# A change to a kernel

A Trainium2 kernel in raw Bass. Each change is traced through the code before it is run; then its result is given, and at the end why.

## The inputs

From the reference program:

~~~python
kernel_name = 'mk_adj_ffn_d2_adj_r2_cae2d3'
~~~

The reference program's inputs, by name, type and shape:

~~~text
x: float32 [8, 1024, 128]
adj: int32 [8, 1024, 1024]
L0_gnn_W: float32 [256, 128]
L0_gnn_b: float32 [128]
L0_ffn_router_w: float32 [32, 128]
L0_ffn_router_b: float32 [32]
L0_ffn_W1: float32 [32, 128, 32]
L0_ffn_b1: float32 [32, 32]
L0_ffn_W2: float32 [32, 32, 128]
L0_ffn_b2: float32 [32, 128]
L1_gnn_a_rel: float32 [5, 128]
L1_gnn_t_rel: float32 [5, 64]
L1_gnn_time_w: float32 [64]
L1_ffn_hl_w: float32 [4, 32, 128]
L1_ffn_hl_b: float32 [4, 32]
L1_ffn_wq: float32 [4, 4, 32, 32]
L1_ffn_wk: float32 [4, 32, 32]
L1_ffn_wv: float32 [4, 32, 32]
L1_ffn_gate_w: float32 [4, 4, 128]
L1_ffn_gate_b: float32 [4, 4]
L1_ffn_ln_g: float32 [32]
L1_ffn_ln_b: float32 [32]
L1_ffn_fc1_w: float32 [32, 32]
L1_ffn_fc1_b: float32 [32]
L1_ffn_fc2_w: float32 [32, 32]
L1_ffn_fc2_b: float32 [32]
L1_ffn_fnorm_g: float32 [32]
L1_ffn_fnorm_b: float32 [32]
L1_ffn_fgate_w: float32 [4, 128]
~~~

## The kernel

This version passes the check below. Parts that the changes do not touch are left out, as marked.

~~~python
from contextlib import ExitStack
import concourse.bass as bass
from concourse import mybir
F32 = mybir.dt.float32
F32R = mybir.dt.float32r
BF16 = mybir.dt.bfloat16
F16 = mybir.dt.float16
I32 = mybir.dt.int32
U32 = mybir.dt.uint32
ALU = mybir.AluOpType
ACT = mybir.ActivationFunctionType
AX = mybir.AxisListType
P = 128
B, N, C = 8, 1024, 128
T = N // P
# ... lines 16 to 20 left out
HALF = (12, 13)
E_MOE, H_MOE = 32, 32
NH, D, NE = 4, 32, 4
HC = E_MOE * H_MOE // P
NREL, TENC = 5, 64
NEG = -9000000000000000.0
BIG = 1.0e30
LOW = -3.0e38
EPS = 1e-5
EPS_FFN = 1e-8
SCALE = float(D) ** 0.5
SLOPE = 0.2
RSQRT_MAGIC = float(0x5F3759DF)
PAIRS = NE * NH // 2
HALF_N = N // 2
# ... lines 36 to 58 left out
def maps_jobs(slot):
# ... lines 60 to 72 left out
    for c in range(2):
        q, r = divmod(k - OT_AT[c], STEPS)
        if r == 0 and 0 <= q < PAIRS:
            jobs.append(("oT", q, c))
    for e in range(NE):
        if slot == MASK_AT(e) + 3:
            jobs += [("gT", e, c) for c in range(2)]
        if slot == MASK_AT(e) + 5:
            jobs.append(("gate", e))
    if s == Q_AT and p % 2 == 0 and p // 2 + 1 < NE:
# ... lines 83 to 89 stand in the diff
        for c in range(2):
            u.append((reader, (name, c), w_rd))
    def norm(which):
        for m in range(LN_UNITS):
            u.append(("dve", ("ln", which, m), 1.2 if m in (0, 1, LN_UNITS - 1) else 0.4))
# ... lines 95 to 107 left out
    for half in range(2):
        for c in range(HC):
            u.append(("pe", ("h", half, c), 1.1))
            if c >= 1:
                u.append(("act", ("h", half, c - 1), 0.1))
        u.append(("act", ("h", half, HC - 1), 0.6))
        for t in range(HT):
# ... lines 115 to 120 stand in the diff
        if 0 <= i - 2 < T:
            both_at = i - 2
            for c in range(2):
                u.append(("pe", ("pT", both_at, c), 0.5))
            for c in range(2):
                u.append(("act", ("pT", both_at, c), 0.6))
# ... lines 127 to 147 left out
def search_units():
    u = []
    for t in range(T + 1):
        if t < T:
            if t == 0:
# ... lines 153 to 159 stand in the diff
            u.append(("dve", ("idx", t), 0.4))
        if t >= 1:
# ... lines 162 to 167 stand in the diff
    if slot < len(PROJECTIONS):
        return ROOM_PROJECTIONS
    return ROOM_MAXES if slot < HEAD else 1.0 if slot < HEAD + ALL else ROOM_DRAIN
def lay(units, begin, end):
# ... lines 172 to 196 left out
MAPS_NO, MAPS_TAKEN = count_jobs([n for s in range(SLOTS_ALL) for n in maps_jobs(s)])
FIRST_NO, FIRST_TAKEN = count_jobs(dict.fromkeys(ring_job(n) for s in FIRST for e, n in s if e == "pe"))
MAPS_BUFS, FIRST_BUFS = 3, 2
# ... lines 200 to 208 left out
def build(nc, a, out):
    with ExitStack() as ctx:
        def sb(name, shape, dt=F32):
            return ctx.enter_context(nc.sbuf_tensor(name, shape, dt))
        def wb(name, shape, dt=F32):
            return work.enter_context(nc.sbuf_tensor(name, shape, dt))
# ... lines 215 to 220 stand in the diff
            return ap[bass.ds(start, n), :].rearrange("(t p) c -> p t c", p=P)
        ident = sb("ident", [P, P])
        identb = sb("identb", [P, P], BF16)
        ones = sb("ones", [1, P])
# ... lines 225 to 229 left out
        w_gnn = sb("w_gnn", [P, 2, C])
        b_gnn = sb("b_gnn", [1, C])
        w_route = sb("w_route", [P, E_MOE])
        b_route = sb("b_route", [1, E_MOE])
        w1 = sb("w1", [P, HC * P])
        b1 = sb("b1", [P, HC])
# ... lines 236 to 244 stand in the diff
        wq = sb("wq", [P, NE, P])
        wk = sb("wk", [P, P])
        wv = sb("wv", [P, P])
        w_gate = sb("w_gate", [P, NE, NH * NE])
# ... lines 249 to 262 left out
        adj_t = [wb(f"adj{i}", [P, N], I32) for i in range(2)]
        pri = [wb(f"pri{i}", [P, N], F16) for i in range(2)]
        top = wb("top", [P, T, 32])
        idx = wb("idx", [P, T, SLOTS], U32)
        feats = [wb(f"feats{i}", [P, HALF[i], C]) for i in range(2)]
# ... lines 268 to 274 stand in the diff
        lots = wb("lots", [1, 2])
        group_above = wb("group_above", [1, 6])
        group_slots = wb("group_slots", [1, 6])
        xn = wb("xn", [P, T, C])
        x1 = wb("x1", [P, T, C])
        xT = wb("xT", [P, N])
# ... lines 281 to 286 left out
        stats = wb("stats", [P, T, 6])
        mv = wb("mv", [P, T, 2])
        nv = wb("nv", [P, T * NH])
        ry = wb("ry", [P, T * NH])
        ra = wb("ra", [P, T * NH])
        rm2 = wb("rm2", [P, T, 2])
        rmax = wb("rmax", [P, T])
        rsum = wb("rsum", [P, T])
        rinv = wb("rinv", [P, T])
        adj2 = [wb(f"adj2_{i}", [P, N], I32) for i in range(2)]
# ... lines 297 to 299 left out
        scratch = wb("scratch", [P, 4, N])
        hid = scratch[:, :, :].rearrange("p n s -> p (n s)").rearrange("p (c s) -> p c s", c=HC)
        zt = [scratch[:, i, :] for i in range(2)]
# ... lines 303 to 318 left out
        gT = wb("gT", [P, N])
# ... lines 320 to 325 left out
        ring_m = [work.enter_context(nc.psum_tensor(f"ring_m{i}", [P, HALF_N], F32)) for i in range(MAPS_BUFS)]
        ring_f = [work.enter_context(nc.psum_tensor(f"ring_f{i}", [P, HALF_N], F32)) for i in range(FIRST_BUFS)]
# ... lines 328 to 330 left out
        def sem(name):
            s = ctx.enter_context(nc.semaphore(name))
            sems.append(s)
            return s
        w_in = sem("w_in")
        consts = sem("consts")
        act_step = sem("act_step")
        vec_m = sem("vec_m")
        vec_f = sem("vec_f")
        vec_s = sem("vec_s")
# ... lines 341 to 346 stand in the diff
        x_in = sem("x_in")
        m_ready = sem("m_ready")
        m_act = sem("m_act")
        m_vec = sem("m_vec")
# ... lines 351 to 353 left out
        xn_ready = sem("xn_ready")
        v_done = sem("v_done")
        oh_read = sem("oh_read")
        adj2_in = [sem(f"adj2_in{i}") for i in range(2)]
        edge_done = sem("edge_done")
        z_time = sem("z_time")
        z_leaky = sem("z_leaky")
        z_exp = sem("z_exp")
# ... lines 362 to 373 left out
        stored = sem("stored")
# ... lines 375 to 379 left out
        def first_taken(eng, name):
            eng.wait_ge(f_act if reader(name) == "act" else f_vec, FIRST_TAKEN[name])
        main_sems = list(sems)
        def clear(group=main_sems):
            nc.all_engine_barrier()
            nc.sync.sem_clear(range(group[0].num, group[0].num + len(group)))
            nc.all_engine_barrier()
        def chain(eng, signal):
            count = [0]
            def step(ins):
                count[0] += 1
                ins.then_inc(signal, 1)
                eng.wait_ge(signal, count[0])
            return step
# ... lines 394 to 402 left out
        def rsqrt(step, y, v, t, eps):
            step(nc.vector.tensor_scalar(v, v, eps, None, ALU.add))
            step(nc.vector.tensor_scalar(t.bitcast(I32), v.bitcast(I32), 1, None, ALU.logical_shift_right))
            step(nc.vector.tensor_scalar(y.bitcast(I32), t.bitcast(I32), -1.0, RSQRT_MAGIC, ALU.mult, ALU.add))
            step(nc.vector.tensor_scalar(v, v, -0.5, None, ALU.mult))
            for _ in range(3):
# ... lines 409 to 415 stand in the diff
                for dst, src in (
                    (w_gnn[:, :, :], a["L0_gnn_W"].rearrange("(k p) o -> p k o", p=P)),
                    (b_gnn[:, :], a["L0_gnn_b"]), (w_route[:, :], a["L0_ffn_router_w"]), (b_route[:, :], a["L0_ffn_router_b"]),
# ... lines 419 to 425 stand in the diff
                    (b_gate[:, :], a["L1_ffn_gate_b"].broadcast_to([P, NH * NE])),
                    (ln_g[:, :], a["L1_ffn_ln_g"].broadcast_to([P, D])), (ln_b[:, :], a["L1_ffn_ln_b"].broadcast_to([P, D])),
                    (fn_g[:, :], a["L1_ffn_fnorm_g"].broadcast_to([P, D])),
                    (fn_b[:, :], a["L1_ffn_fnorm_b"].broadcast_to([P, D])),
                    (w_fgate[:, :], a["L1_ffn_fgate_w"]),
                ):
                    sp.dma_start(dst, src).then_inc(w_in, 16)
                    loads.append(dst)
                sp.wait_ge(consts, 1)
                for n in range(NH):
# ... lines 436 to 442 left out
                    ):
                        sp.dma_start(dst, src).then_inc(w_in, 16)
# ... lines 445 to 447 left out
            def _(pool):
# ... lines 449 to 461 left out
                nc.gpsimd.iota(iota_e[:, :], [[1, E_MOE]], base=0, channel_multiplier=0,
                               allow_small_or_imprecise_dtypes=True).then_inc(consts, 1)
                pool.wait_ge(consts, 2)
# ... lines 465 to 471 left out
                nc.gpsimd.affine_select(out=spread[:, :, :], in_=spread[:, :, :], compare_op=ALU.not_equal, fill=BIG,
                                        base=0, pattern=[[-1, E_MOE], [0, H_MOE]], channel_multiplier=1).then_inc(consts, 1)
                pool.wait_ge(consts, 3)
            @block.vector
            def _(dve):
                step = chain(dve, vec_m)
                step(nc.vector.memset(ks[96:P, :, :].bitcast(F32), 0.0))
                step(nc.vector.memset(ks[96:98, :, :].bitcast(F32), 1.0))
                step(nc.vector.memset(group_above[:, :], float(SLOTS)))
                step(nc.vector.memset(group_slots[:, :], 0.0))
# ... lines 482 to 506 stand in the diff
            def _(dve):
                nc.vector.memset(zt[0][0:B, 0:C], 0.0).then_inc(v_done, 1)
            @block.sync
            def _(sp):
                sp.wait_ge(v_done, 1)
                sp.dma_start(table.rearrange("(b r) c -> b r c", b=B)[:, N, :], zt[0][0:B, 0:C]).then_inc(table_st, 16)
                sp.wait_ge(table_st, 16)
        clear()
        with nc.Fori(0, B // TABLE_GROUP) as group:
            with nc.Block() as block:
# ... lines 517 to 523 left out
                def _(sp):
                    for i in range(TABLE_GROUP):
                        sp.dma_start(raw[i], rows(x_d, group * (TABLE_GROUP * N) + i * N)).then_inc(raw_in[i], 16)
                    for i in range(TABLE_GROUP):
                        sp.wait_ge(v_done, i + 1)
                        sp.dma_start(rows(table, group * (TABLE_GROUP * TROWS) + i * TROWS), scaled[i]).then_inc(table_st, 16)
                    sp.wait_ge(table_st, 16 * TABLE_GROUP)
                @block.vector
                def _(dve):
                    step = chain(dve, vec_m)
                    for i in range(TABLE_GROUP):
                        dve.wait_ge(raw_in[i], 16)
                        for t in range(T):
                            last = nc.vector.bn_stats(many_stats[:, i * T + t, :], raw[i][:, t, :])
                    step(last)
                    for t in range(tiles):
                        last = nc.vector.bn_aggr(many_mv[:, t, :], many_stats[:, t, :])
                    step(last)
                    step(nc.vector.tensor_copy(nv[:, 0:tiles], many_mv[:, :, 1]))
                    rsqrt(step, ry[:, 0:tiles], nv[:, 0:tiles], ra[:, 0:tiles], EPS)
                    for i in range(TABLE_GROUP):
                        for t in range(T):
                            last = nc.vector.tensor_scalar(scaled[i][:, t, :], raw[i][:, t, :], many_mv[:, i * T + t, 0:1],
                                                           ry[:, i * T + t:i * T + t + 1], ALU.subtract, ALU.mult)
                        last.then_inc(v_done, 1)
            clear()
        def half_tiles(c):
            return range(HT * c, HT * (c + 1))
        def bank(c):
            return slice(c * HALF_N, (c + 1) * HALF_N)
        def cols(t):
            return slice(t * P, (t + 1) * P)
# ... lines 556 to 567 left out
        def body(maps, first, search, mixing):
            with nc.Block() as block:
# ... lines 570 to 577 left out
                def _(sp):
# ... lines 579 to 586 left out
                    for slot in range(SLOTS_ALL):
                        if mixing is not None and slot == MIX_STORE:
                            sp.wait_ge(mix_v, MIXED)
                            sp.dma_start(rows(mixed_d, mixing * N), mix).then_inc(mix_stored, 16)
                        for job in maps_jobs(slot - 1) if maps is not None and slot else []:
# ... lines 592 to 598 left out
                            if job == ("sxN", 1):
                                maps_taken(sp, job)
                                sp.dma_start(rows(sx_d, maps * N), sxn[:, :, :, :].rearrange("p t n d -> p t (n d)")).then_inc(stored, 16)
                        for kind, name in units(slot, "sp"):
                            if name[0] == "x":
                                if maps is not None:
                                    sp.wait_ge(x3_stored, 16)
                                sp.dma_start(x1[:, :, :], rows(x_d, first * N)).then_inc(x_in, 16)
                                if maps is not None:
                                    sp.wait_ge(m_ready, MAPS_NO[("x3T", 1)] + 1)
                                sp.dma_start(xn[:, :, :], rows(table, first * TROWS)).then_inc(x_in, 16)
                            if name[0] == "adj2":
                                i = name[1]
                                if i >= 2:
                                    sp.wait_ge(edge_done, i - 1)
# ... lines 614 to 632 stand in the diff
                        h = int(first_slot >= HALF[0])
                        for slot in range(first_slot, first_slot + slots):
                            nc.gpsimd.indirect_dma_start(feats[h][:, slot - h * HALF[0], :], None, table[:, :],
                                                         bass.IndirectOffsetOnAxis(ap=idx[:, t, slot:slot + 1], axis=0)).then_inc(got[h], 16)
# ... lines 637 to 648 left out
                    for slot in range(SLOTS_ALL):
                        if mixing is not None and slot == MIX_WEIGH:
                            pool.wait_ge(mix_v, WEIGHTED)
                            for e in (2, 3):
                                nc.gpsimd.tensor_tensor(expert(e), expert(e), gl[:, :, :, e:e + 1].broadcast_to([P, T, NH, D]), ALU.mult).then_inc(mix_p, 1)
                            pool.wait_ge(mix_p, 2)
                            nc.gpsimd.tensor_tensor(expert(2), expert(2), expert(3), ALU.add).then_inc(mix_p, 1)
# ... lines 656 to 663 left out
                def _(pe):
# ... lines 665 to 678 left out
                    def first_unit(name):
                        kind = name[0]
                        if kind in ("xn0T", "x1T", "x2T", "aggT"):
# ... lines 682 to 686 left out
                            src = agg if kind == "aggT" else xn
# ... lines 688 to 747 left out
                    def maps_job(name):
# ... lines 749 to 751 left out
                        elif kind in ("sxT", "k", "q"):
                            c = name[-1]
                            w, src = {"sxT": (w_hl[:, :], x3T), "k": (wk[:, :], sT), "q": (wq[:, name[1] % NE, :], sT)}[kind]
# ... lines 755 to 851 left out
                def _(act):
                    def first_unit(name):
                        kind = name[0]
                        src = dst = None
                        if kind in ("time", "exp"):
# ... lines 857 to 860 left out
                            else:
                                act.wait_ge(z_leaky, i + 1)
                                nc.scalar.activation(zt[i % 2], zt[i % 2], ACT.Exp, bias=rmax[:, i:i + 1],
                                                     accum_out=rsum[:, i:i + 1]).then_inc(z_exp, 1)
                            return
                        act.wait_ge(f_ready, FIRST_NO[name] + 1)
                        src = ring_f[FIRST_NO[name] % FIRST_BUFS]
# ... lines 868 to 880 left out
                    def maps_job(name):
                        kind = name[0]
                        act.wait_ge(m_ready, MAPS_NO[name] + 1)
                        src = ring_m[MAPS_NO[name] % MAPS_BUFS]
# ... lines 885 to 903 left out
                    for slot in range(SLOTS_ALL):
                        k = slot - HEAD
                        if mixing is not None and slot == MIX_EXP:
                            act.wait_ge(mix_v, SHIFTED)
                            nc.scalar.activation(gl[:, :, :, :], gl[:, :, :, :], ACT.Exp).then_inc(act_step, 1)
                        if maps is not None:
# ... lines 910 to 913 left out
                            if 0 <= k < ALL:
# ... lines 915 to 918 left out
                                nc.scalar.activation(probs[k % PROBS][:, 0:w], pc[k % 2][:, 0:w], ACT.Exp, scale=SCALE).then_inc(pr_ready, 1)
# ... lines 920 to 922 left out
                            if 0 <= k - LAG < ALL and (k - LAG) % STEPS in (STEPS_0 - 1, STEPS - 1):
                                p, c = (k - LAG) // STEPS, int((k - LAG) % STEPS == STEPS - 1)
                                act.wait_ge(av_done, k - LAG + 1)
                                if p == 0:
                                    act.wait_ge(m_ready, MAPS_NO[("sxN", 1)] + 1)
                                else:
# ... lines 929 to 935 stand in the diff
                    turn_m, did_m = steps(dve, vec_m)
                    turn_s, did_s = steps(dve, vec_s)
                    def norm_unit(which, m):
                        v, y, a1 = nv[:, 0:T], ry[:, 0:T], ra[:, 0:T]
                        turn_f()
# ... lines 941 to 964 left out
                        else:
                            if which < 2:
                                dve.wait_ge(f_ready, FIRST_NO[(("xn0T", 1), ("x1T", 1))[which]] + 1)
                            for t in range(T):
                                last = nc.vector.tensor_scalar(xn[:, t, :], x1[:, t, :], mv[:, t, 0:1], y[:, t:t + 1],
                                                               ALU.subtract, ALU.mult)
                            last.then_inc(xn_ready, 1)
                    def first_unit(name):
# ... lines 973 to 978 stand in the diff
                            src = ring_f[FIRST_NO[key] % FIRST_BUFS]
                        if kind in ("gnn", "y"):
                            c = name[1]
                            if kind == "gnn":
                                dve.wait_ge(x_in, 32)
                            mine = slice(HT * c, HT * (c + 1))
                            x1h = x1[:, mine, :].rearrange("p t c -> p (t c)")
                            nc.vector.scalar_tensor_tensor(x1h, src[:, :], 0.0, x1h, ALU.max, ALU.add).then_inc(f_vec, 1)
                        elif kind == "logit":
                            nc.vector.tensor_copy(logits[:, :, :].rearrange("p t e -> p (t e)"), src[:, 0:T * E_MOE]).then_inc(f_vec, 1)
# ... lines 989 to 1015 left out
                        elif kind == "mask":
                            i = name[1]
                            dve.wait_ge(adj2_in[i % 2], 16 * (i // 2 + 1))
                            nc.vector.tensor_scalar(edge[:, :], adj2[i % 2][:, :], 1.0, NEG, ALU.not_equal, ALU.mult).then_inc(edge_done, 1)
                        elif kind == "s":
                            _, i, c = name
                            if c == 0:
                                dve.wait_ge(edge_done, i + 1)
                                if i >= 2:
                                    first_taken(dve, ("pT", i - 2, 1))
                            nc.vector.tensor_tensor_reduce(out=zt[i % 2][:, bank(c)], in0=src[:, :], in1=edge[:, bank(c)], scale=1.0,
                                                           scalar=-3.4e38, op0=ALU.add, op1=ALU.max,
                                                           accum_out=rm2[:, i, c:c + 1]).then_inc(f_vec, 1)
                        elif kind == "rmax":
# ... lines 1030 to 1037 left out
                            else:
                                turn_f()
                                did_f(nc.vector.scalar_tensor_tensor(r1, r1, SLOPE, r1, ALU.mult, ALU.min))
                        elif kind == "leaky":
                            i = name[1]
                            dve.wait_ge(z_time, i + 1)
# ... lines 1044 to 1049 stand in the diff
                            nc.vector.scalar_tensor_tensor(x1[:, i, :], src[:, 0:P], rinv[:, i:i + 1], x1[:, i, :],
                                                           ALU.mult, ALU.add).then_inc(f_vec, 1)
                    limits = {}
                    def search_unit(name):
                        kind, t = name[0], name[1]
                        if kind == "pri":
# ... lines 1056 to 1061 left out
                            nc.vector.scalar_tensor_tensor(pri[0][:, :], adj_t[t % 2][:, :], 0.0, revj[:, :], ALU.not_equal, ALU.mult).then_inc(adj_free, 1)
                            dve.wait_ge(adj_free, t + 1)
# ... lines 1064 to 1076 left out
                        elif kind == "plan":
# ... lines 1078 to 1089 left out
                            limits[t] = (dve.value_load(plan_int[0:1, 3 * t:3 * t + 1], min_val=0, max_val=COUNTED),
                                         *(dve.value_load(plan_int[0:1, 3 * t + 1 + h:3 * t + 2 + h], min_val=0,
                                                          max_val=16 * B * T * HALF[h]) for h in range(2)))
# ... lines 1093 to 1107 left out
                        elif kind == "feats":
# ... lines 1109 to 1125 left out
                            else:
                                with dve.If(largest > GROUPS[3][0]):
                                    with dve.If(largest > GROUPS[4][0]):
                                        reduce_slots(part_max[:, :], HALF[1])
                                    with dve.Else():
# ... lines 1131 to 1136 stand in the diff
                            did_s(nc.vector.scalar_tensor_tensor(agg[:, t, :], agg[:, t, :], floor[:, t:t + 1], part_max[:, :],
                                                                 ALU.max, ALU.max))
                    def maps_job(name):
                        kind = name[0]
                        dve.wait_ge(m_ready, MAPS_NO[name] + 1)
                        src = ring_m[MAPS_NO[name] % MAPS_BUFS]
                        if kind in ("k", "q"):
# ... lines 1144 to 1149 left out
                            nc.vector.tensor_tensor(low[:, bank(c)], src[:, :], high[:, bank(c)].bitcast(F32), ALU.subtract).then_inc(m_vec, 1)
                        elif kind == "sxN":
                            nc.vector.tensor_scalar(pad[:, bank(name[1])], src[:, :], 0.0, None, ALU.not_equal)
                            nc.vector.tensor_copy(sxf[:, bank(name[1])], src[:, :]).then_inc(m_vec, 1)
                        elif kind == "max":
# ... lines 1155 to 1158 left out
                            nc.vector.tensor_reduce(mrow[:, g, i, c:c + 1], src[:, 0:w], AX.X, ALU.max).then_inc(m_vec, 1)
# ... lines 1160 to 1169 left out
                        elif kind == "gate":
                            g2 = gl[:, :, :, :].rearrange("p t n e -> p t (n e)")
                            add = b_gate[:, :].rearrange("p (o m) -> p o m", o=1).broadcast_to([P, T, NH * NE]) if name[1] == 0 else g2
# ... lines 1173 to 1190 left out
                    def mixing_step(m):
# ... lines 1192 to 1199 left out
                        elif m == 2:
                            dve.wait_ge(act_step, 1)
# ... lines 1202 to 1215 left out
                    for slot in range(SLOTS_ALL):
# ... lines 1217 to 1220 left out
                        for m in range(MIXED) if mixing is not None else []:
                            if MIX_AT[m] == slot:
                                mixing_step(m)
                        for layer, name in units(slot, "dve"):
# ... lines 1225 to 1241 stand in the diff
        clear()
        work.close()
        tile = [P, T, C]
        res = sb("res", tile)
# ... lines 1246 to 1273 left out
        with nc.Fori(0, B // GROUP) as group:
            with nc.Block() as block:
# ... lines 1276 to 1288 left out
                def _(sp):
                    for i in range(GROUP):
                        sp.dma_start(mixed[i][:, :, :], rows(mixed_d, group * (GROUP * N) + i * N)).then_inc(mixed_in[i], 16)
                    for i in range(GROUP):
                        sp.dma_start(xr[i][:, :, :], rows(x3_d, group * (GROUP * N) + i * N)).then_inc(xr_in[i], 16)
                    for i in range(GROUP):
                        after(sp, "final", i)
                        sp.dma_start(rows(out, group * (GROUP * N) + i * N), xr[i][:, :, :]).then_inc(out_stored, 16)
                    sp.wait_ge(out_stored, 16 * GROUP)
                @block.tensor
                def _(pe):
                    for name, i in stages("pe"):
                        dst = opened(pe, name, i)
                        if name == "turn1" or name == "turn2":
                            src = hn[i] if name == "turn1" else centred[i]
                            after(pe, "bias1" if name == "turn1" else "bias2", i)
                            for t in range(T):
                                last = nc.tensor.transpose(dst[:, t * P:(t + 1) * P], src[:, t, :], ident[:, :])
                        elif name == "fc1":
                            after(pe, "copy1", i)
                            for c in range(2):
                                cs = slice(c * HALF_N, (c + 1) * HALF_N)
                                last = nc.tensor.matmul(dst[:, cs], w_fc1[:, :], fT[i][:, cs], start=True, stop=True)
                        elif name == "fc2":
                            after(pe, "mask1", i)
                            for t in range(T):
                                ts = slice(t * P, (t + 1) * P)
                                nc.tensor.matmul(dst[:, ts], h1[i][:, ts], w_fc2[:, :], start=True, stop=False)
                                last = nc.tensor.matmul(dst[:, ts], ones[:, :], b_fc2[:, :], start=False, stop=True)
                        else:
                            after(pe, "copy2", i)
                            for t in range(T):
                                last = nc.tensor.matmul(dst[:, t * NH:(t + 1) * NH], fT[i][:, t * P:(t + 1) * P], w_fgate[:, :], start=True, stop=True)
                        last.then_inc(done[name], 1)
                @block.scalar
                def _(act):
                    for name, i in stages("act"):
                        if name in ("square1", "square2"):
                            after(act, "centre1" if name == "square1" else "centre2", i)
                            ins = nc.scalar.activation(squares[i][:, :, :], centred[i][:, :, :], ACT.Square)
                        elif name in ("copy1", "copy2"):
                            turn = "turn1" if name == "copy1" else "turn2"
                            after(act, turn, i)
                            ins = nc.scalar.activation(fT[i][:, :], filled(turn, i)[:, :], ACT.Copy)
                        elif name == "relu":
                            after(act, "fc1", i)
                            ins = nc.scalar.activation(h1[i][:, :], filled("fc1", i)[:, :], ACT.Relu, bias=b_fc1[:, 0:1])
                        else:
                            after(act, "shift", i)
                            ins = nc.scalar.activation(pm[i][:, :], pm[i][:, :], ACT.Exp)
                        ins.then_inc(done[name], 1)
                @block.gpsimd
                def _(pool):
                    for name, i in stages("pool"):
                        if name == "resid":
                            pool.wait_ge(mixed_in[i], 16)
                            ins = nc.gpsimd.tensor_tensor(mixed[i][:, :, :], mixed[i][:, :, :], res[:, :, :], ALU.add)
                        elif name in ("gain1", "gain2"):
                            k = name[-1]
                            after(pool, "centre" + k, i)
                            after(pool, "square" + k, i)
                            c3 = heads(centred[i][:, :, :])
                            ins = nc.gpsimd.tensor_tensor(c3, c3, each_row(ln_g if k == "1" else fn_g), ALU.mult)
                        elif name in ("bias1", "bias2"):
                            k = name[-1]
                            after(pool, "scale" + k, i)
                            ins = nc.gpsimd.tensor_tensor(heads((hn if k == "1" else centred)[i][:, :, :]), heads(centred[i][:, :, :]),
                                                          each_row(ln_b if k == "1" else fn_b), ALU.add)
                        elif name == "skip":
                            after(pool, "mask2", i)
                            ins = nc.gpsimd.tensor_tensor(mixed[i][:, :, :], mixed[i][:, :, :], hn[i][:, :, :], ALU.add)
                        else:
                            after(pool, "weigh", i)
                            pool.wait_ge(xr_in[i], 16)
                            ins = nc.gpsimd.tensor_tensor(xr[i][:, :, :], xr[i][:, :, :], centred[i][:, :, :], ALU.add)
                        ins.then_inc(done[name], 1)
# ... lines 1365 to 1450 left out
~~~

## The check

Each version is built for the chip and then run in the instruction-level simulator with its race detector on. The run must end, and the outputs must be finite and agree with the reference within bounds. A version can fail by a data race, a semaphore race, a deadlock, NaN or inf, wrong values, a read of memory that it has not written, or a refusal by the build. The simulator fills memory that was never written with NaN and refuses most reads of bytes that still belong to an earlier tile.

## Change 1, to the kernel above

~~~diff
--- before.py
+++ after.py
@@ -83,7 +83,7 @@
         jobs += [("q", p // 2 + 1, c) for c in range(2)]
     return jobs
 def first_units(with_maps):
-    u = [("sp", ("x",), 3.0)]
+    u = [("sp", ("x",), 3.0), ("dve", ("flag",), 0.1)]
     def both(name, reader, w_pe, w_rd):
         for c in range(2):
             u.append(("pe", (name, c), w_pe))
@@ -115,6 +115,7 @@
             u.append(("pe", ("y", half, t), 2.0))
         u.append(("dve", ("y", half), 0.6))
     norm(1)
+    u.append(("sp", ("x2",), 0.0))
     both("x2T", "act", 0.5, 0.6)
     u.append(("dve", ("q2T",), 0.6))
     for i in range(T + 3):
@@ -153,7 +154,7 @@
                 u += [("sp", ("adj", 0), 0.0), ("sp", ("adj", 1), 0.0)]
             elif t + 1 < T:
                 u.append(("sp", ("adj", t + 1), 0.0))
-            u.append(("dve", ("pri", t), 1.1))
+            u += [("dve", ("pri", t), 1.1), ("act", ("others", t), 0.3)]
             u += [("dve", ("top", t, 0), 1.1), ("dve", ("rest", t, 0), 1.1), ("dve", ("top", t, 1), 1.1)]
             u += [("dve", ("degrees", t), 0.3), ("sp", ("degrees", t), 4.0), ("dve", ("plan", t), 1.0)]
             u.append(("dve", ("more", t), 3.3 if t == 0 else 0.3))
@@ -162,6 +163,9 @@
             u += [("dve", ("feats", t - 1, 0), 1.5), ("dve", ("feats", t - 1, 1), 0.3), ("dve", ("agg", t - 1), 0.3)]
         if t < T:
             u.append(("pool", ("gather", t), 0.0))
+        if t == T - 1:
+            u += [("dve", ("beyond", t), 0.1), ("sp", ("beyond", t), 1.0)]
+    u.append(("dve", ("flag", T - 1), 0.2))
     return u
 ROOM_PROJECTIONS, ROOM_MAXES, ROOM_DRAIN = 2.0, 1.0, 0.5
 def room(slot):
@@ -215,6 +219,8 @@
         table = nc.dram_tensor("table", [B * TROWS, C], F32).ap()
         mixed_d = nc.dram_tensor("mixed_d", [B * N, C], F32).ap()
         sx_d = nc.dram_tensor("sx_d", [B * N, C], F32).ap()
+        x2_d = nc.dram_tensor("x2_d", [B * N, C], F32).ap()
+        x3_rel = nc.dram_tensor("x3_rel", [N, C], F32).ap()
         x3_d = nc.dram_tensor("x3_d", [B * N, C], F32).ap()
         x_d, adj_d = a["x"], a["adj"]
         def rows(ap, start, n=N):
@@ -236,9 +242,9 @@
         w2 = sb("w2", [P, HC, C])
         b2 = sb("b2", [E_MOE, C])
         a_rel = sb("a_rel", [P, NREL])
-        t_rel = sb("t_rel", [P, TENC])
+        minus_half = sb("minus_half", [P, 1])
         time_w = sb("time_w", [P, TENC])
-        e_time = sb("e_time", [P, 1])
+        e_time = sb("e_time", [P, NREL])
         w_hl = sb("w_hl", [P, P])
         b_hl_col = sb("b_hl_col", [P, 1])
         b_hl_row = sb("b_hl_row", [1, P])
@@ -268,7 +274,12 @@
         part_max = wb("part_max", [P, C])
         found = wb("found", [P, COUNTED])
         degree = wb("degree", [P, T])
+        others = wb("others", [P, T])
+        beyond = wb("beyond", [P, 1])
+        flag_next = wb("flag_next", [1, 1])
+        flag_now = wb("flag_now", [1, 1], U32)
         degree_row = wb("degree_row", [1, P])
+        beyond_row = degree_row
         plan = wb("plan", [1, 3])
         plan_int = wb("plan_int", [1, 3 * T], U32)
         taken = wb("taken", [1, 6])
@@ -341,6 +352,10 @@
         adj_in = [sem(f"adj_in{i}") for i in range(2)]
         adj_free = sem("adj_free")
         degrees_ready = sem("degrees_ready")
+        others_ready = sem("others_ready")
+        beyond_ready = sem("beyond_ready")
+        beyond_in = sem("beyond_in")
+        x2_stored = sem("x2_stored")
         row_in = sem("row_in")
         idx_ready = sem("idx_ready")
         feats_free = sem("feats_free")
@@ -409,7 +424,20 @@
                 step(nc.vector.tensor_tensor(t, y, y, ALU.mult))
                 step(nc.vector.tensor_tensor(t, t, v, ALU.mult))
                 step(nc.vector.scalar_tensor_tensor(y, t, 1.5, y, ALU.add, ALU.mult))
+        def layernorm(step, dst, src):
+            for t in range(T):
+                last = nc.vector.bn_stats(stats[:, t, :], src[:, t, :])
+            step(last)
+            for t in range(T):
+                last = nc.vector.bn_aggr(mv[:, t, :], stats[:, t, :])
+            step(last)
+            step(nc.vector.tensor_copy(nv[:, 0:T], mv[:, :, 1]))
+            rsqrt(step, ry[:, 0:T], nv[:, 0:T], ra[:, 0:T], EPS)
+            for t in range(T):
+                last = nc.vector.tensor_scalar(dst[:, t, :], src[:, t, :], mv[:, t, 0:1], ry[:, t:t + 1], ALU.subtract, ALU.mult)
+            return last
         loads = []
+        t_rel, times = (scratch[:, 2 + i, 0:NREL * TENC] for i in range(2))
         with nc.Block() as block:
             @block.sync
             def _(sp):
@@ -419,7 +447,7 @@
                     (w1[:, :], a["L0_ffn_W1"]), (b1[:, :], a["L0_ffn_b1"]),
                     (w2[:, :, :], a["L0_ffn_W2"].rearrange("(c p) d -> p c d", p=P)), (b2[:, :], a["L0_ffn_b2"]),
                     (a_rel[:, :], a["L1_gnn_a_rel"]),
-                    (t_rel[:, :], a["L1_gnn_t_rel"][0:1, :].broadcast_to([P, TENC])),
+                    (t_rel, a["L1_gnn_t_rel"].rearrange("(o r) t -> o (r t)", o=1).broadcast_to([P, NREL * TENC])),
                     (time_w[:, :], a["L1_gnn_time_w"].broadcast_to([P, TENC])),
                     (w_hl[:, :], a["L1_ffn_hl_w"]), (b_hl_col[:, :], a["L1_ffn_hl_b"].rearrange("o p -> p o")),
                     (b_hl_row[:, :], a["L1_ffn_hl_b"]),
@@ -482,25 +510,28 @@
                 for g, (above, slots) in enumerate(GROUPS):
                     step(nc.vector.memset(group_above[:, g:g + 1], float(above)))
                     step(nc.vector.memset(group_slots[:, g:g + 1], 16.0 * slots))
+                step(nc.vector.memset(minus_half[:, :], -0.5))
                 step(nc.vector.memset(plan[:, :], 0.0))
                 dve.wait_ge(w_in, 16 * len(loads))
-                w, k, r = (zt[0][:, m * TENC:(m + 1) * TENC] for m in range(3))
-                step(nc.vector.tensor_scalar(k, time_w[:, :], 0.15915494309189535, 0.25, ALU.mult, ALU.add))
+                w, k, r = (zt[0][:, m * NREL * TENC:(m + 1) * NREL * TENC] for m in range(3))
+                for rel in range(NREL):
+                    step(nc.vector.tensor_scalar(times[:, rel * TENC:(rel + 1) * TENC], time_w[:, :], rel + 1.0, None, ALU.mult))
+                step(nc.vector.tensor_scalar(k, times, 0.15915494309189535, 0.25, ALU.mult, ALU.add))
                 step(nc.vector.tensor_scalar(k, k, 12582912.0, None, ALU.add))
                 step(nc.vector.tensor_scalar(k, k, -12582912.0, None, ALU.add))
-                step(nc.vector.scalar_tensor_tensor(r, k, -6.28125, time_w[:, :], ALU.mult, ALU.add))
+                step(nc.vector.scalar_tensor_tensor(r, k, -6.28125, times, ALU.mult, ALU.add))
                 step(nc.vector.scalar_tensor_tensor(r, k, -0.0019350051879882812, r, ALU.mult, ALU.add))
                 step(nc.vector.scalar_tensor_tensor(r, k, -3.0199159819567e-07, r, ALU.mult, ALU.add))
                 step(nc.vector.tensor_scalar(r, r, 1.5707963267948966, None, ALU.add))
                 step(nc.vector.tensor_scalar(r, r, 3.1415925, -3.1415925, ALU.min, ALU.max))
                 nc.vector.tensor_copy(w, r).then_inc(v_done, 1)
                 dve.wait_ge(act_step, 1)
-                step(nc.vector.tensor_tensor(w, k, t_rel[:, :], ALU.mult))
-                step(nc.vector.tensor_reduce(e_time[:, :], w, AX.X, ALU.add))
+                step(nc.vector.tensor_tensor(w, k, t_rel, ALU.mult))
+                step(nc.vector.tensor_reduce(e_time[:, :], w.rearrange("p (r t) -> p r t", r=NREL), AX.X, ALU.add))
             @block.scalar
             def _(act):
                 act.wait_ge(v_done, 1)
-                nc.scalar.activation(zt[0][:, TENC:2 * TENC], zt[0][:, 0:TENC], ACT.Sin).then_inc(act_step, 1)
+                nc.scalar.activation(zt[0][:, NREL * TENC:2 * NREL * TENC], zt[0][:, 0:NREL * TENC], ACT.Sin).then_inc(act_step, 1)
         clear()
         with nc.Block() as block:
             @block.vector
@@ -614,19 +645,27 @@
                                 elif i == 0:
                                     sp.wait_ge(f_ready, FIRST_NO[("y", 1)] + 1)
                                 sp.dma_start(adj2[i % 2][:, :], adj_d[bass.ds(first * N + i * P, P), :]).then_inc(adj2_in[i % 2], 16)
+                            if name[0] == "x2":
+                                first_taken(sp, ("y", 1))
+                                sp.dma_start(rows(x2_d, first * N), x1[:, :, :]).then_inc(x2_stored, 16)
+                            if name[0] == "beyond":
+                                sp.wait_ge(beyond_ready, 1)
+                                sp.dma_start(beyond_row[0:1, :], beyond[:, :]).then_inc(beyond_in, 16)
                             if name[0] == "degrees":
                                 sp.wait_ge(degrees_ready, name[1] + 1)
                                 sp.dma_start(degree_row[0:1, :], degree[:, name[1]:name[1] + 1]).then_inc(row_in, 16)
                             if name[0] == "adj":
                                 t = name[1]
                                 if t >= 2:
-                                    sp.wait_ge(adj_free, t - 1)
+                                    sp.wait_ge(others_ready, t - 1)
                                 sp.dma_start(adj_t[t % 2][:, :], adj_d[bass.ds(search * N + t * P, P), :]).then_inc(adj_in[t % 2], 16)
                     if maps is not None:
                         sp.wait_ge(x3_stored, 16)
                         sp.wait_ge(stored, 16)
                     if mixing is not None:
                         sp.wait_ge(mix_stored, 16)
+                    if first is not None:
+                        sp.wait_ge(x2_stored, 16)
                 @block.gpsimd
                 def _(pool):
                     def gather(t, first_slot, slots):
@@ -929,7 +968,13 @@
                                     act.wait_ge(m_ready, MAPS_NO[("oT", p - 1, c)] + 1)
                                 nc.scalar.activation(osb[:, c, :], acc[:, :], ACT.Copy).then_inc(o_out, 1)
                         for _, name in units(slot, "act"):
-                            first_unit(name)
+                            if name[0] == "others":
+                                t = name[1]
+                                act.wait_ge(adj_free, t + 1)
+                                nc.scalar.activation(adj_t[t % 2][:, :].bitcast(F32), adj_t[t % 2][:, :], ACT.Square, bias=minus_half[:, 0:1],
+                                                     accum_out=others[:, t:t + 1]).then_inc(others_ready, 1)
+                            else:
+                                first_unit(name)
                 @block.vector
                 def _(dve):
                     turn_f, did_f = steps(dve, vec_f)
@@ -973,6 +1018,10 @@
                         kind = name[0]
                         if kind == "ln":
                             return norm_unit(name[1], name[2])
+                        if kind == "flag":
+                            did_f(nc.vector.tensor_copy(flag_now[0:1, :], flag_next[0:1, :]))
+                            turn_f()
+                            return None
                         key = name[:2] if kind == "y" else name
                         if key in FIRST_NO:
                             dve.wait_ge(f_ready, FIRST_NO[key] + 1)
@@ -1044,6 +1093,8 @@
                             nc.vector.scalar_tensor_tensor(zt[i % 2], zt[i % 2], SLOPE, zt[i % 2], ALU.mult, ALU.max).then_inc(z_leaky, 1)
                         elif kind == "pv":
                             i = name[1]
+                            if i == 0:
+                                dve.wait_ge(x2_stored, 16)
                             turn_f()
                             did_f(nc.vector.reciprocal(rinv[:, i:i + 1], rsum[:, i:i + 1]))
                             turn_f()
@@ -1131,6 +1182,15 @@
                                         reduce_slots(part_max[:, :], GROUPS[3][1])
                                 with dve.Else():
                                     nc.vector.memset(part_max[:, :], LOW).then_inc(feats_free, 1)
+                        elif kind == "beyond":
+                            dve.wait_ge(others_ready, T)
+                            nc.vector.tensor_reduce(beyond[:, :], others[:, :], AX.X, ALU.max).then_inc(beyond_ready, 1)
+                        elif kind == "flag":
+                            dve.wait_ge(beyond_in, 16)
+                            turn_s()
+                            did_s(nc.vector.tensor_reduce(flag_next[0:1, :], beyond_row[0:1, :], AX.X, ALU.max))
+                            turn_s()
+                            did_s(nc.vector.tensor_scalar(flag_next[0:1, :], flag_next[0:1, :], N / 4 + 1.0, None, ALU.is_gt))
                         elif kind == "agg":
                             turn_s()
                             dve.wait_ge(feats_free, 2 * t + 2)
@@ -1225,17 +1285,131 @@
                             (first_unit if layer == "first" else search_unit)(name)
                         for name in mine[len(soon):]:
                             maps_job(name)
+        def relations(batch):
+            flag = nc.values_load(flag_now[0:1, 0:1], min_val=0, max_val=1)
+            clear()
+            z, valid, part, pT = (scratch[:, i, :] for i in range(4))
+            h_tile, q_tile, x2_tile, x3_tile = (gT[:, cols(i)] for i in range(4))
+            with nc.If(flag > 0):
+                with nc.Block() as block:
+                    @block.sync
+                    def _(sp):
+                        sp.dma_start(x1[:, :, :], rows(x2_d, batch * N)).then_inc(x_in, 16)
+                    @block.gpsimd
+                    def _(pool):
+                        nc.gpsimd.memset(x3_tile, 0.0).then_inc(consts, 1)
+                    @block.vector
+                    def _(dve):
+                        dve.wait_ge(x_in, 16)
+                        layernorm(chain(dve, vec_m), xn, x1).then_inc(xn_ready, 1)
+                    @block.tensor
+                    def _(pe):
+                        pe.wait_ge(xn_ready, 1)
+                        for c in range(2):
+                            for k, t in enumerate(half_tiles(c)):
+                                last = nc.tensor.transpose(ring_m[c][:, cols(k)], xn[:, t, :], ident[:, :])
+                            last.then_inc(m_ready, 1)
+                    @block.scalar
+                    def _(act):
+                        for c in range(2):
+                            act.wait_ge(m_ready, c + 1)
+                            nc.scalar.activation(xT[:, bank(c)], ring_m[c][:, :], ACT.Copy).then_inc(act_step, 1)
+                clear()
+                with nc.Fori(0, T) as i:
+                    with nc.Block() as block:
+                        @block.sync
+                        def _(sp):
+                            sp.dma_start(adj2[0][:, :], adj_d[bass.ds(batch * N + i * P, P), :]).then_inc(adj2_in[0], 16)
+                            sp.dma_start(h_tile, xT[:, bass.ds(i * P, P)]).then_inc(x_in, 16)
+                            sp.dma_start(x2_tile, x2_d[bass.ds(batch * N + i * P, P), :]).then_inc(x_in, 16)
+                            sp.wait_ge(v_done, NREL + 2)
+                            sp.dma_start(x3_rel[bass.ds(i * P, P), :], x3_tile).then_inc(stored, 16)
+                            sp.wait_ge(stored, 16)
+                        @block.gpsimd
+                        def _(pool):
+                            nc.gpsimd.memset(z, 0.0).then_inc(consts, 1)
+                            nc.gpsimd.memset(valid, 0.0).then_inc(consts, 1)
+                        @block.vector
+                        def _(dve):
+                            step = chain(dve, vec_m)
+                            dve.wait_ge(consts, 2)
+                            dve.wait_ge(adj2_in[0], 16)
+                            dve.wait_ge(x_in, 32)
+                            for r in range(NREL):
+                                if r:
+                                    dve.wait_ge(m_ready, r)
+                                nc.vector.tensor_scalar(q_tile, h_tile, a_rel[:, r:r + 1], None, ALU.mult).then_inc(v_done, 1)
+                                dve.wait_ge(act_step, r + 1)
+                                step(nc.vector.scalar_tensor_tensor(part, adj2[0][:, :], float(r + 1), part, ALU.is_equal, ALU.mult))
+                                step(nc.vector.tensor_tensor(z, z, part, ALU.add))
+                                step(nc.vector.tensor_scalar(part, adj2[0][:, :], float(r + 1), None, ALU.is_equal))
+                                nc.vector.tensor_tensor(valid, valid, part, ALU.add).then_inc(edge_done, 1)
+                                dve.wait_ge(edge_done, r + 1)
+                            step(nc.vector.scalar_tensor_tensor(z, z, SLOPE, z, ALU.mult, ALU.max))
+                            step(nc.vector.tensor_scalar(valid, valid, -1.0, -NEG, ALU.add, ALU.mult))
+                            step(nc.vector.tensor_tensor(z, z, valid, ALU.add))
+                            step(nc.vector.tensor_reduce(rmax[:, 0:1], z, AX.X, ALU.max))
+                            nc.vector.tensor_scalar(rmax[:, 0:1], rmax[:, 0:1], -1.0, None, ALU.mult).then_inc(v_done, 1)
+                            dve.wait_ge(z_exp, 1)
+                            step(nc.vector.reciprocal(rinv[:, 0:1], rsum[:, 0:1]))
+                            dve.wait_ge(m_ready, NREL + 3)
+                            nc.vector.scalar_tensor_tensor(x3_tile, ring_m[2][:, 0:P], rinv[:, 0:1], x2_tile, ALU.mult, ALU.add).then_inc(v_done, 1)
+                        @block.tensor
+                        def _(pe):
+                            for r in range(NREL):
+                                pe.wait_ge(v_done, r + 1)
+                                if r:
+                                    pe.wait_ge(act_step, r)
+                                for c in range(2):
+                                    last = nc.tensor.matmul(ring_m[c][:, :], q_tile, xT[:, bank(c)], start=True, stop=True)
+                                last.then_inc(m_ready, 1)
+                            pe.wait_ge(z_exp, 1)
+                            for c in range(2):
+                                for k, j in enumerate(half_tiles(c)):
+                                    last = nc.tensor.transpose(ring_m[c][:, cols(k)], z[:, cols(j)], ident[:, :])
+                                last.then_inc(m_ready, 1)
+                            pe.wait_ge(act_step, NREL + 2)
+                            for j in range(T):
+                                last = nc.tensor.matmul(ring_m[2][:, 0:P], pT[:, cols(j)], xn[:, j, :], start=(j == 0), stop=(j == T - 1))
+                            last.then_inc(m_ready, 1)
+                        @block.scalar
+                        def _(act):
+                            for r in range(NREL):
+                                act.wait_ge(m_ready, r + 1)
+                                if r:
+                                    act.wait_ge(edge_done, r)
+                                nc.scalar.activation(part[:, bank(0)], ring_m[0][:, :], ACT.Identity, bias=e_time[:, r:r + 1])
+                                nc.scalar.activation(part[:, bank(1)], ring_m[1][:, :], ACT.Identity, bias=e_time[:, r:r + 1]).then_inc(act_step, 1)
+                            act.wait_ge(v_done, NREL + 1)
+                            nc.scalar.activation(z, z, ACT.Exp, bias=rmax[:, 0:1], accum_out=rsum[:, 0:1]).then_inc(z_exp, 1)
+                            for c in range(2):
+                                act.wait_ge(m_ready, NREL + 1 + c)
+                                nc.scalar.activation(pT[:, bank(c)], ring_m[c][:, :], ACT.Copy).then_inc(act_step, 1)
+                    clear()
+                with nc.Block() as block:
+                    @block.sync
+                    def _(sp):
+                        sp.dma_start(x1[:, :, :], rows(x3_rel, 0)).then_inc(x_in, 16)
+                    @block.vector
+                    def _(dve):
+                        dve.wait_ge(x_in, 16)
+                        layernorm(chain(dve, vec_m), xn, x1).then_inc(xn_ready, 1)
+                        dve.wait_ge(xn_ready, 1)
+                    @block.gpsimd
+                    def _(pool):
+                        nc.gpsimd.memset(x3_tile, 0.0).then_inc(consts, 1)
+                clear()
         body(None, None, 0, None)
         clear()
         body(None, 0, 1, None)
-        clear()
+        relations(0)
         body(0, 1, 2, None)
-        clear()
+        relations(1)
         with nc.Fori(1, B - 2) as b:
             body(b, b + 1, b + 2, b - 1)
-            clear()
+            relations(b + 1)
         body(B - 2, B - 1, None, B - 3)
-        clear()
+        relations(B - 1)
         body(B - 1, None, None, B - 2)
         clear()
         body(None, None, None, B - 1)
~~~

### Trace

1. Hunks in order.
   - `first_units` gains `("dve", ("flag",))` and `("sp", ("x2",))`. `search_units` gains ACT `others`, DVE `beyond`, SP `beyond` and a last DVE `flag`.
   - DRAM gains `x2_d` and `x3_rel`. SBUF drops `t_rel` [P,64], adds `minus_half`, `others`, `beyond`, `flag_next` and `flag_now`, and widens `e_time` to 5 columns. `beyond_row` is `degree_row`.
   - Four semaphores are added.
   - `layernorm` is added, and setup time encoding is widened to 320 columns on `scratch` rows 0, 2 and 3.
   - SP units: `x2` store, `beyond` turn, and `adj` now waits on `others_ready`. An end wait on `x2_stored` is added.
   - ACT squares `adj_t` in place. DVE gets `flag`, `beyond` and a wait in `pv`.
   - `relations` is added and replaces five `clear()` calls.

2. Space and clearing. 256 bytes per partition of `t_rel` go. The additions are 4+16+32+4+4+4, so the total falls even with small padding. The new semaphores sit before `main_sems = list(sems)`, and `clear` spans `len(group)`, so they are reset.

3. Setup. Is `scratch` wide enough? `w, k, r` take 3*320 = 960 of 1024 columns. `t_rel` and `times` take columns 0:320 of rows 2 and 3, which are disjoint. `t_rel` is loaded with `w_in` and read after `dve.wait_ge(w_in, 16 * len(loads))`. `times` is written under `step`. For rel=0 the factor is 1.0, so column 0 keeps the old value. ACT reads 0:320 and writes 320:640 (`k`) after `v_done` 1, and DVE multiplies after `act_step` 1. The reduction of [P,5,64] gives [P,5]. The old users of `e_time` (ACT `time`, DVE `rmax`) are left out; whether they index column 0 is not printed.

4. ACT `others`, t=0: `adj_free` ≥ 1 follows the `pri` read of `adj_t[0]`, then Square overwrites the same bytes. t=1 uses `adj_t[1]`. SP `adj` 2 waits `others_ready` 1, which means `others(0)` finished both its read and its write. `adj` 7 waits 6, which is `others(5)`, same buffer. Could DVE read `adj_t` again after `pri`? In the lines printed, no DVE unit but `pri` reads `adj_t`. That closes the overwrite, as far as printed.
   Arithmetic: 0 and 1 both give 0.25, sum 256. One entry of 2 gives 258. The threshold is 257.0. `minus_half` is set in setup, and the bias is [P,1].

5. Could ACT's new wait form a cycle? `others(t)` is laid after `pri(t)`, and SP needs only `others(t-2)` for `adj(t)`. A cycle could come from ACT and DVE ordering search and first units oppositely within one slot. The merging lines are left out. Nothing printed shows such an order.

6. `beyond`: DVE waits `others_ready` 8 and reduces all eight columns, each written by then. SP waits `beyond_ready` 1 and overwrites `degree_row`. Is `plan(7)` still reading it? `plan(7)` precedes `beyond` on DVE, whose queue is in order, and `plan(7)` ends in value loads of its result. The last `degrees` DMA was consumed by that plan. DVE `flag` waits `beyond_in` 16, with a sole incrementer, then `turn_s` separates the max from the in-place compare.

7. Flag handover. Body 1 (search 0) leaves `flag_next` for batch 0. Body 2 (first 0, search 1) copies it to `flag_now` as its first DVE unit, then overwrites `flag_next` at the search's end, on the same engine and behind the `turn_f()` that follows the copy. `relations(0)` follows. The loop at b=1 runs first 2 and `relations(2)`; b=5 runs first 6 and `relations(6)`. After it come first 7 and `relations(7)`, using the flag from search 7 at b=5. No unwritten flag is read. `flag_now` is U32, and 0.0 or 1.0 converts within `max_val=1`.
   `values_load` stands before `clear()`, after the Block. The copy is waited on by the `turn_f()` behind it, and every later DVE increment that other engines wait for comes after that. The next overwrite is behind the barrier.

8. `x2` store: `first_taken(sp, ("y", 1))` means both halves of `x1` are final. `norm(1)` only reads `x1`. The next writer, `pv` 0, waits `x2_stored` 16. Can SP block here while DVE needs SP? The unit is laid after all of `norm(1)`, so `y` 1 is well ahead of it. The pv wait comes after `x2T`, `q2T` and softmax work. The end wait holds only when `first is not None`, matching the issue.

9. `relations`, first block. `x1` is loaded, `xn` written, PE gets `xn_ready` 1, transposes go to `ring_m[0]` and `ring_m[1]` (4x128 fp32 = 2048 bytes, one bank each), and ACT copies to `xT`. The last `act_step` and the pool `consts` increment have no wait of their own before `clear()`. Is that an unordered clear? The printed code of `body(None, None, 0, None)` formerly ended on `did_s` of `agg`, with no `turn_s` printed after the slot loop, then `clear()`. The barrier evidently covers engine completion. The Trainium skill does not describe the builder's barrier beyond a drain waiting for idle.

10. Inner loop by hand.
    - r=0: `v_done` 1, PE, `m_ready` 1, ACT, `act_step` 1, DVE, `edge_done` 1.
    - r=1: DVE rewrites `q_tile` after `m_ready` 1. PE rewrites the banks after `act_step` 1. ACT rewrites `part` after `edge_done` 1.
    - r=4: `v_done` 5, `m_ready` 5, `act_step` 5.
    - Then rmax gives `v_done` 6 = NREL+1, then `z_exp` 1. Transposes give `m_ready` 6 and 7, copies `act_step` 6 and 7 = NREL+2, the product `m_ready` 8 = NREL+3, and x3 `v_done` 7 = NREL+2.

    All waits match. The two `x_in` DMAs are waited for as a full 32. `ring_m[2]` exists since `MAPS_BUFS` is 3. `start` only on j=0 is one accumulation group in one bank. VectorE takes one PSUM input, and GpSimd touches only SBUF.

11. Mathematics: `(valid-1)*9e15` gives NEG or 0. `pT` is [j, i] against `xn` [j, c]. The result is added to `x2_tile`.
    The last block reloads `x1` from `x3_rel` and normalises into `xn`. The SP lines guard `x1` with `x3_stored` and `xn` with the `x3T` job, so those are what the next maps consume. Are `gT` or `scratch` live across bodies? `gT` is filled by maps jobs inside the body, and `zt` and `hid` belong to the first layer. Other aliases are left out.

12. Weighing. No printed line fails. The unseen items are `e_time` indexing, slot merging and aliases of `scratch`. The parent passed while counting only entries equal to 1, so the inputs probably leave the flag 0 and the branch untaken, though it must build. The riskiest new access is the in-place Square on `adj_t` against the next load, closed by `sp.wait_ge(others_ready, t - 1)`. The forecast is a pass.

Verdict before the run: it passes the check (chance of passing: 77 in 100).

### Result

The version passed the check.

## Why change 1 passed

A near version failed with a data race:

~~~text
RaceCondition: Single-core race (core 0)
WRITE(flag_now) without proper synchronization with prior op READ(flag_now) which is Activation_sequencer instruction #140, but this WRITE is only synchronized with Activation_sequencer instructions through #138.
Prior Instruction I-4976 : ACT TensorLoad out=[R[Activation_tmp_load_flag_now_4974]] in=[dt.uint32@flag_now_set:[[1, 1], [1, 1]]] 
Current Instruction I-9640 : DVE TensorCopy wait:S[adj_free]>=1 out=[dt.uint32@flag_now_set:[[1, 1], [1, 1]]] in=[dt.float32@flag_next_set:[[1, 1], [1, 1]]]  update:S[vec_f]++1
~~~

From that version to this one:

~~~diff
--- before.py
+++ after.py
@@ -1288,4 +1288,5 @@
         def relations(batch):
             flag = nc.values_load(flag_now[0:1, 0:1], min_val=0, max_val=1)
+            clear()
             z, valid, part, pT = (scratch[:, i, :] for i in range(4))
             h_tile, q_tile, x2_tile, x3_tile = (gT[:, cols(i)] for i in range(4))
@@ -1295,4 +1296,7 @@
                     def _(sp):
                         sp.dma_start(x1[:, :, :], rows(x2_d, batch * N)).then_inc(x_in, 16)
+                    @block.gpsimd
+                    def _(pool):
+                        nc.gpsimd.memset(x3_tile, 0.0).then_inc(consts, 1)
                     @block.vector
                     def _(dve):
@@ -1322,9 +1326,12 @@
                             sp.dma_start(x3_rel[bass.ds(i * P, P), :], x3_tile).then_inc(stored, 16)
                             sp.wait_ge(stored, 16)
+                        @block.gpsimd
+                        def _(pool):
+                            nc.gpsimd.memset(z, 0.0).then_inc(consts, 1)
+                            nc.gpsimd.memset(valid, 0.0).then_inc(consts, 1)
                         @block.vector
                         def _(dve):
                             step = chain(dve, vec_m)
-                            step(nc.vector.memset(z, 0.0))
-                            step(nc.vector.memset(valid, 0.0))
+                            dve.wait_ge(consts, 2)
                             dve.wait_ge(adj2_in[0], 16)
                             dve.wait_ge(x_in, 32)
@@ -1389,19 +1396,18 @@
                         layernorm(chain(dve, vec_m), xn, x1).then_inc(xn_ready, 1)
                         dve.wait_ge(xn_ready, 1)
+                    @block.gpsimd
+                    def _(pool):
+                        nc.gpsimd.memset(x3_tile, 0.0).then_inc(consts, 1)
                 clear()
         body(None, None, 0, None)
         clear()
         body(None, 0, 1, None)
-        clear()
         relations(0)
         body(0, 1, 2, None)
-        clear()
         relations(1)
         with nc.Fori(1, B - 2) as b:
             body(b, b + 1, b + 2, b - 1)
-            clear()
             relations(b + 1)
         body(B - 2, B - 1, None, B - 3)
-        clear()
         relations(B - 1)
         body(B - 1, None, None, B - 2)
~~~

The riskiest spot is the reuse of `flag_now` across bodies. In `relations`, `nc.values_load(flag_now[0:1, 0:1], ...)` makes engines load the flag into registers. The next body's DVE `flag` unit rewrites the same word with `nc.vector.tensor_copy(flag_now[0:1, :], flag_next[0:1, :])`. Nothing in that copy waits for another engine's load.

In this version `clear()` stands directly after `values_load` and outside `with nc.If(flag > 0)`. Its all-engine barriers therefore order every load before the next copy, whichever way the branch goes.

The near version had `clear()` before `relations(...)` and none after the load, apart from those inside the `If`. With the branch not taken (likely the reported path), no barrier lay between load and copy. The message names this pair: prior `ACT TensorLoad` I-4976 is Activation_sequencer instruction #140, while DVE `TensorCopy` I-9640 is synchronized only through #138.

The deciding rule comes from the message: a write must be synchronized with an earlier read by another engine. The architecture page agrees, since engines run in parallel and meet only through semaphores.

The opposite order, copy before load, lost its preceding `clear()`. `turn_f()` after the copy, with later cross-engine waits, likely covers it, and the checker raised nothing. The other near edits move the memsets of `z` and `valid` to Pool and add two Pool memsets of `x3_tile`; they are not what the message names.

On a chip. No chip run of this version is shown, and a pass in the simulator leaves that open.

The trace in hindsight. The forecast was right. Step 7 decided it: "The next overwrite is behind the barrier" is the ordering that the near version lacked. It does not say that the barrier must also stand outside the `If`, and step 12 ranks the in-place Square as riskiest instead.

Step 1 is false: "replaces five `clear()` calls"; the diff removes four, and four `relations` calls are added. Step 7 also calls the copy the body's "first DVE unit", but in the message the copy carries a wait for `adj_free` ≥ 1, which the `pri` unit signals, so that unit runs before it.

Steps 3, 5, 11 and 12 rest on left-out lines (`e_time` indexing, slot merging, aliases, data). Step 9 infers what the barrier covers from passing code. The pass settles slot order and clearing for this run. Whether the relation branch executed, and so its values, stays not run as far as printed.

To carry over. When a flag in SBUF is loaded into several engines' registers for a branch and rewritten in the next round, check that a barrier or wait lies after the loads on the path that skips the branch, since barriers inside it order nothing there.
